# A change to a kernel

A Trainium2 kernel in raw Bass. Each change is traced through the code before it is run; then its result is given, and at the end why.

## The inputs

From the reference program:

~~~python
kernel_name = 'mk_sandwich_d1_jaxref_r4_3a0c24'
~~~

The reference program's inputs, by name, type and shape:

~~~text
L0_attn_x: float32 [16, 1024, 256]
L0_attn_Wq: float32 [256, 256]
L0_attn_Wk: float32 [256, 256]
L0_attn_Wv: float32 [256, 256]
L0_attn_Wo: float32 [256, 256]
L0_attn_lambda_q1: float32 [8]
L0_attn_lambda_k1: float32 [8]
L0_attn_lambda_q2: float32 [8]
L0_attn_lambda_k2: float32 [8]
L0_attn_subln_g: float32 [16]
L0_ffn_gate_w: float32 [32, 256]
L0_ffn_gate_b: float32 [32]
L0_ffn_w1: float32 [32, 257, 1024]
L0_ffn_w2: float32 [32, 1025, 256]
~~~

## The kernel

This version passes the check below. Parts that the changes do not touch are left out, as marked.

~~~python
import math
from contextlib import ExitStack
import numpy as np
import concourse.bass as bass
from concourse import mybir
F32 = mybir.dt.float32
BF16 = mybir.dt.bfloat16
ALU = mybir.AluOpType
ACT = mybir.ActivationFunctionType
AX = mybir.AxisListType
P = 128
S, D = 1024, 256
HEADS, HD = 16, 8
QKH = 2 * HEADS
VD = 2 * HD
EXPERTS, HIDDEN, TOPK = 32, 1024, 8
TILES = S // P
KC = D // P
HALF = S // 2
PARTS = 3
PAIR = 2
STACK_BUFS = 4
QUAD = 4
PRODUCTS = 6 * HD
SCORE_ROW, TRY_ROW = 0, 64
# ... lines 26 to 30 left out
def stack_loads(queue, q_scr, k_scr, first_head, q_stack, k_stack, loaded):
    heads_q = q_scr[bass.ds(first_head, QUAD)].rearrange("h r d s -> (r d) h s")
    heads_k = k_scr[bass.ds(first_head, QUAD)].rearrange("h r d s -> (r d) h s")
    for first_row in (SCORE_ROW, TRY_ROW):
        row = first_row
        for parts in (3, 2, 1):
            rows = parts * HD
            queue.dma_start(q_stack[row:row + rows].rearrange("r pair c s -> r (pair c) s"),
                            heads_q[0:rows]).then_inc(loaded, 16)
# ... lines 40 to 47 left out
def hinted(nc, eng, first, end, slot=None):
    head = {} if slot is None else {eng.engine: slot}
    return nc.Fori(first, end, engines=(eng.engine,), hint_back_edge=True, head_slot=head)
class Build:
    def __init__(self, nc, io, batches, ctx):
        self.nc, self.io, self.B = nc, io, batches
        def shared(name, shape):
            return ctx.enter_context(nc.sbuf_tensor(name, shape, F32))
# ... lines 56 to 71 left out
    def project(self):
        nc, io, B = self.nc, self.io, self.B
        CHUNKS = 2 * KC
        RING = CHUNKS
        pairs = B // 2
        with ExitStack() as ctx:
            def sb(name, shape, dt=F32):
                return ctx.enter_context(nc.sbuf_tensor("pr_" + name, shape, dt))
            def sem(name):
                return ctx.enter_context(nc.semaphore("pr_" + name))
# ... lines 82 to 85 left out
            eps, minus_half, zeros = sb("eps", [P, TILES]), sb("minus_half", [P, TILES]), sb("zeros", [P, TILES])
# ... lines 87 to 94 left out
            parts = sb("parts", [P, RING, PARTS, S], BF16)
# ... lines 96 to 100 left out
            ones_set, stacks_loaded = sem("ones_set"), sem("stacks_loaded")
# ... lines 102 to 110 left out
            dve_step, pool_step, passed = sem("dve_step"), sem("pool_step"), sem("passed")
# ... lines 112 to 114 left out
            def batches(eng, slot, drain):
# ... lines 116 to 121 left out
                if pairs > 2:
                    with hinted(nc, eng, 1, pairs - 1) as i:
# ... lines 124 to 128 left out
            def _(sp):
# ... lines 130 to 137 left out
                for h in range(P // VD):
                    sp.dma_start(self.gain[h * VD:(h + 1) * VD], io["subln_g"].rearrange("(d o) -> d o", o=1)).then_inc(
# ... lines 140 to 147 left out
                sp.wait_ge(ones_set, 1)
                row = SCORE_ROW + PRODUCTS
                sp.dma_start(self.k_stack[row:row + PARTS].rearrange("r u pair c s -> r (u pair c) s"),
                             ones[:].unsqueeze(1).to_broadcast([PARTS, QUAD * STACK_BUFS, S])).then_inc(later_loaded, 16)
# ... lines 152 to 154 left out
                def batch(n, u, more):
                    if more:
                        load(n + 3, 1 - u)
                    for ch in range(CHUNKS):
# ... lines 159 to 162 left out
                        for r in range(PARTS):
                            sp.dma_start(dst[:, r, side], parts[:, ch, r, :]).then_inc(parts_stored[ch], 16)
# ... lines 165 to 169 left out
                if pairs > 2:
                    with hinted(nc, sp, 0, pairs - 2) as i:
                        for u in range(2):
                            batch(2 * i + u, u, True)
                for n in range(B - 4, B):
# ... lines 175 to 177 left out
                    stack_loads(sp, self.q_scr, self.k_scr, QUAD * u, self.q_stack[:, u], self.k_stack[:, u], stacks_loaded)
# ... lines 179 to 186 left out
            def _(pool):
                nc.gpsimd.memset(eps[:], EPS).then_inc(pool_set, 1)
                nc.gpsimd.memset(minus_half[:], -0.5).then_inc(pool_set, 1)
                nc.gpsimd.memset(zeros[:], 0.0).then_inc(pool_set, 1)
                nc.gpsimd.memset(ones[:], 1.0).then_inc(ones_set, 1)
                pool.wait_ge(pool_set, 3)
                pool.wait_ge(ones_set, 1)
                pool.sem_inc(part3_done, 2)
                def scale(m):
# ... lines 196 to 198 left out
                    if not (isinstance(m, int) and m == 0):
# ... lines 200 to 204 left out
                    nc.gpsimd.tensor_tensor(bias[:], zeros[:], shift[:], ALU.subtract).then_inc(rstd_done, 1)
                def add(c, ch):
                    pool.wait_ge(products_done, c + 2 - ch % 2 + 2)
                    out = rotated[:, ch // 2, ch % 2]
                    nc.gpsimd.tensor_tensor(out, out, from_odd[:, ch % 2], ALU.add if ch % 2 else ALU.subtract).then_inc(
                        add_done, 1)
                def third_part(c, ch):
                    pool.wait_ge(part2_done, c + 1)
                    nc.gpsimd.tensor_tensor(parts[:, ch, 2], rest[:, ch % 2], parts[:, ch, 1], ALU.subtract).then_inc(
# ... lines 214 to 232 left out
            def _(act):
                act.sem_inc(t_copied, 2)
                act.sem_inc(v_copied, 2)
                for u in range(2):
                    act.sem_inc(v_stored[u], 16)
                for j in range(RING):
                    act.sem_inc(parts_stored[j], 16 * PARTS)
                def normalise(m, u):
                    act.wait_ge(rstd_done, m + 1)
                    if not (isinstance(m, int) and m == 0):
# ... lines 243 to 247 left out
                def copy_transposed(m, u, j):
# ... lines 249 to 251 left out
                    nc.scalar.copy(xn_t[:, u, j % KC, (j // KC) * HALF:(j // KC + 1) * HALF], ps_t[:, j % 2]).then_inc(
                        t_copied, 1)
                def first_part(c, n, ch):
                    act.wait_ge(add_done, c + 1 + 2)
                    act.wait_ge(parts_stored[ch], 16 * PARTS * (n + 1))
                    nc.scalar.copy(parts[:, ch, 0], rotated[:, ch // 2, ch % 2]).then_inc(part1_done, 1)
                def second_part(c, ch):
                    act.wait_ge(rest_done, c + 1 + 2)
                    nc.scalar.copy(parts[:, ch, 1], rest[:, ch % 2]).then_inc(part2_done, 1)
# ... lines 261 to 287 left out
            def _(dve):
                dve.sem_inc(products_done, 2)
                dve.sem_inc(add_done, 2)
                dve.sem_inc(rest_done, 2)
                def statistics(m, i, u):
                    dve.wait_ge(x_loaded[u], 16 * (i + 1))
                    if not (isinstance(m, int) and m == 0):
# ... lines 295 to 299 left out
                    if not (isinstance(m, int) and m == 0):
                        dve.wait_ge(rstd_done, m)
                    dve.sem_inc(passed, 1)
# ... lines 303 to 305 left out
                def leave_out(c, ch):
                    dve.wait_ge(part1_done, c + 1)
                    dve.wait_ge(part3_done, c - 1 + 2)
                    nc.vector.tensor_tensor(rest[:, ch % 2], rotated[:, ch // 2, ch % 2], parts[:, ch, 0], ALU.subtract).then_inc(
# ... lines 310 to 337 left out
            def _(pe):
                pe.sem_inc(v_done, 8)
# ... lines 340 to 348 left out
                def slot(n, i, u, ch, has, more, more2):
# ... lines 350 to 354 left out
                    for half in range(2):
                        for k in range(KC):
                            last = nc.tensor.matmul(
                                ps_q[:, ch % 2, half * HALF:(half + 1) * HALF], w[:, k, ch // KC, cols],
                                xn_t[:, u, k, half * HALF:(half + 1) * HALF], start=(k == 0), stop=(k == KC - 1))
# ... lines 360 to 372 left out
    def attend(self):
        nc, io, B = self.nc, self.io, self.B
        quads = B * QKH // QUAD
        BUFS = STACK_BUFS
        AHEAD = 1
        GROUPS = 2 * TILES
        LAG = 2
        HEAD = 14
        HALVES = 2 * 2 * GROUPS
        SLOTS = 3
        E_BUFS = 16
        E_GROUPS = E_BUFS // QUAD
        TRIES = QUAD * TILES
# ... lines 386 to 391 stand in the diff
            def sb(name, shape, dt=F32):
                return ctx.enter_context(nc.sbuf_tensor("at_" + name, shape, dt))
            def sem(name):
                return ctx.enter_context(nc.semaphore("at_" + name))
# ... lines 396 to 412 stand in the diff
            ps_m = ctx.enter_context(nc.psum_tensor("at_ps_m", [P, 2, S], F32))
            ps_o = ctx.enter_context(nc.psum_tensor("at_ps_o", [P, HALF], F32))
            lam_loaded, lam_dots, lam_exps = sem("lam_loaded"), sem("lam_dots"), sem("lam_exps")
            lam_done, lam_step, ones_set, largest_set = sem("lam_done"), sem("lam_step"), sem("ones_set"), sem("largest_set")
            stacks_loaded = [sem(f"stacks_loaded{u}") for u in range(BUFS)]
            rows_loaded = [[sem(f"rows_loaded{c}{u}") for u in range(BUFS)] for c in range(2)]
# ... lines 419 to 435 stand in the diff
                return {BUFS * HALVES - 2: 0, BUFS * HALVES - 1: 2}.get(at, at % SLOTS)
            def scores_since(u, j):
                return {0: 2, 1: 4, BUFS * HALVES - 2: 2, BUFS * HALVES - 1: 4}.get(HALVES * u + j, SLOTS)
            @block.sync
            def _(sp):
                for j, name in enumerate(("lambda_q1", "lambda_k1", "lambda_q2", "lambda_k2")):
                    sp.dma_start(lam_in[:, j], io[name].unsqueeze(0).to_broadcast([P, HD])).then_inc(lam_loaded, 16)
                def load_stacks(n, u):
                    stack_loads(sp, self.q_scr, self.k_scr, QUAD * n, q_stack[:, u], k_stack[:, u], stacks_loaded[u])
                def load_rows(n, u, c):
                    sp.wait_ge(split_done, 2 * n + c + 1)
                    maxima = self.max_scr[bass.ds(2 * n + c, 1)]
                    by_block = maxima.rearrange("o r pair (t g q) -> g (o pair t) r q", t=TILES, q=BLK)
                    for g in range(P // BLK):
                        sp.dma_start(by_block[g], parts[BLK * g:BLK * g + SIDE]).then_inc(max_stored, 16)
                    sp.wait_ge(max_stored, 16 * (P // BLK) * (2 * n + c + 1))
                    row = SCORE_ROW + PRODUCTS
                    sp.dma_start(q_stack[row:row + PARTS, u, :, c], maxima.rearrange("o r pair s -> (o r) pair s")).then_inc(
                        rows_loaded[c][u], 16)
                def load_v(n, u):
                    sp.dma_start(v[:, u, :, VD * TILES:2 * VD * TILES],
                                 self.v_scr[bass.ds(2 * n, 2)].rearrange("h p m -> p h m")).then_inc(v_loaded[u], 16)
                def move_totals(n, c):
                    sp.wait_ge(sums_read, 2 * n + c + 1 + 1)
                    sp.sem_inc(passed, 1)
                    sp.wait_ge(crossed_done, 2 * n + 2)
# ... lines 462 to 474 stand in the diff
                        load_v(n + AHEAD, (u + AHEAD) % BUFS)
                    move_totals(n, 0)
                def second_half(n, u, more, load):
                    if more:
                        load_rows(n + AHEAD, (u + AHEAD) % BUFS, 1)
                    move_totals(n, 1)
                    if load:
                        sp.wait_ge(scores_done, HALVES * (n + 1))
                        load_stacks(n + BUFS, u)
                sp.wait_ge(ones_set, ONES)
                for u in range(AHEAD):
                    load_v(u, u)
# ... lines 487 to 536 stand in the diff
                                            neg_lam[:].unsqueeze(2).to_broadcast([P, BLOCKS, VD]), ALU.mult).then_inc(pool_step, 1)
                    nc.gpsimd.tensor_tensor(both[:], s1_s2, s1_s2, ALU.mult).then_inc(pool_step, 1)
                    pool.wait_ge(pool_step, base + 1)
                    nc.gpsimd.tensor_tensor(attn[:], by_block[:, :, 0:VD], second[:], ALU.add).then_inc(pool_step, 1)
                    pool.wait_ge(pool_step, base + 2)
                    nc.gpsimd.tensor_tensor(both[:], both[:], sixteen_eps[:], ALU.mult).then_inc(pool_step, 1)
                    pool.wait_ge(pool_step, base + 3)
                    nc.gpsimd.tensor_tensor(square[:], attn[:], attn[:], ALU.mult).then_inc(pool_step, 1)
                    step = 5
                    width = VD // 2
                    while width:
                        pool.wait_ge(pool_step, base + step)
                        nc.gpsimd.tensor_tensor(square[:, :, 0:width], square[:, :, 0:width], square[:, :, width:2 * width],
                                                ALU.add).then_inc(pool_step, 1)
                        step, width = step + 1, width // 2
                    pool.wait_ge(pool_step, base + step)
                    nc.gpsimd.tensor_tensor(mean_eps[:], square[:, :, 0], both[:], ALU.add).then_inc(pool_step, 1)
# ... lines 554 to 580 stand in the diff
                nc.scalar.activation(lam_exp[:], lam_dot[:], ACT.Exp).then_inc(lam_exps, 1)
                act.sem_inc(exp_done, SLOTS)
                act.sem_inc(sums_read, 1)
                def exponentials(n, u, first, end):
                    for j in range(first, end):
                        act.wait_ge(scores_done, HALVES * n + j + 1)
                        if j % QUAD == 0:
                            act.wait_ge(sums_done, GROUPS * n + j // QUAD + 1 - E_GROUPS + E_GROUPS)
                        nc.scalar.activation(e[:, j % E_BUFS], ps_e[:, bank(u, j)], ACT.Exp,
                                             scale=SCALE).then_inc(exp_done, 1)
                def copy_sums(n, c):
                    act.wait_ge(sums_done, GROUPS * n + TILES * (c + 1) + E_GROUPS)
                    act.wait_ge(crossed_done, 2 * n + 2)
                    nc.scalar.copy(sums[:, c], ps_o[:]).then_inc(sums_read, 1)
                def turn(n, u, last):
                    exponentials(n, u, COPY_AT, HALVES // 2 + COPY_AT)
                    copy_sums(n, 0)
                    exponentials(n, u, HALVES // 2 + COPY_AT, HALVES)
                    if not last:
                        exponentials(n + 1, (u + 1) % BUFS, 0, COPY_AT)
                    copy_sums(n, 1)
                exponentials(0, 0, 0, COPY_AT)
                with hinted(nc, act, 0, loops, slot=ACT_HEAD) as i:
                    for u in range(BUFS):
                        turn(BUFS * i + u, u, False)
                for u in range(BUFS):
# ... lines 607 to 649 stand in the diff
                last.then_inc(lam_step, 1)
                dve.wait_ge(lam_step, 1)
                nc.vector.reduce_sum(lam_dot[:], lam_prod[:], AX.X).then_inc(lam_dots, 1)
                dve.wait_ge(lam_exps, 1)
# ... lines 654 to 670 stand in the diff
                for u in range(BUFS):
                    pe.sem_inc(stacks_loaded[u], 16 * STACK_DMAS)
                def score(n, u, j):
                    c, kt, pair, half = j // 32, j // QUAD % TILES, j // 2 % 2, j % 2
                    rows = slice(SCORE_ROW, SCORE_ROW + PRODUCTS + PARTS)
                    pe.wait_ge(exp_done, HALVES * n + j + 1 - scores_since(u, j) + SLOTS)
                    nc.tensor.matmul(ps_e[:, bank(u, j)],
                                     k_stack[rows, u, pair, c, kt * P:(kt + 1) * P],
                                     q_stack[rows, u, pair, c, half * HALF:(half + 1) * HALF],
                                     start=True, stop=True, tile_position=(SCORE_ROW, 0)).then_inc(scores_done, 1)
                def weighted_sums(i, u, g, columns):
# ... lines 682 to 687 left out
                    if columns.start == 0:
                        pe.wait_ge(exp_done, HALVES * n + QUAD * (g + 1) + SLOTS)
                    first = (0 if c else VD * TILES) + kt
                    for tile in range(QUAD):
                        last = nc.tensor.matmul(
                            ps_o[32 * tile:32 * tile + 32, columns],
                            v[:, u, tile // 2, first:first + 2 * VD * TILES - kt:TILES],
                            e[:, (QUAD * g + tile) % E_BUFS, columns],
                            start=(kt == 0), stop=(kt == TILES - 1 and columns.stop == HALF), tile_position=(0, 32 * tile))
                    if columns.stop == HALF:
                        last.then_inc(sums_done, 1)
                def attempt(m, u, j, half):
                    c, pair, t = j // SIDE, j % SIDE // TILES, j % TILES
                    rows = slice(TRY_ROW, TRY_ROW + PRODUCTS)
                    if half == 0:
                        pe.wait_ge(max_done, TRIES * m + j + 1)
                    last = nc.tensor.matmul(ps_m[:, j % 2, half * HALF:(half + 1) * HALF],
                                            q_stack[rows, u, pair, c, t * P:(t + 1) * P],
                                            k_stack[rows, u, pair, c, half * HALF:(half + 1) * HALF],
                                            start=True, stop=True, tile_position=(TRY_ROW, 0))
                    if half == 1:
                        last.then_inc(tries_done, 1)
                def period(i, u, g, tries, last_quad=True, this_quad=True):
                    n = BUFS * i + u
                    i2, u2 = i + (u + AHEAD) // BUFS, (u + AHEAD) % BUFS
                    if g % TILES == 0 and this_quad:
                        pe.wait_ge(rows_loaded[g // TILES][u], 16 * (i + 1))
                    if g == 0 and tries:
                        pe.wait_ge(stacks_loaded[u2], 16 * STACK_DMAS * (i2 + 1))
                    for x in range(QUAD):
                        done = (g - LAG) % GROUPS
                        columns = {(0, False): slice(0, HALF // 2), (2, False): slice(HALF // 2, HALF),
                                   (2, True): slice(0, HALF)}.get((x, done % TILES == 0))
                        if columns is not None:
                            if g >= LAG and this_quad:
                                weighted_sums(i, u, done, columns)
                            elif g < LAG and last_quad:
                                weighted_sums(i - (u == 0), (u - 1) % BUFS, done, columns)
                        if this_quad:
                            score(n, u, QUAD * g + x)
                        if tries:
                            attempt(n + AHEAD, u2, 2 * g + x // 2, x % 2)
                for u in range(AHEAD):
                    pe.wait_ge(stacks_loaded[u], 16 * STACK_DMAS)
                    for j in range(TRIES):
                        for half in range(2):
                            attempt(u, u, j, half)
                for g in range(HEAD):
                    period(0, 0, g, True, last_quad=False)
                def turn(i, u, tries, next_tries, next_quad):
                    for g in range(HEAD, GROUPS):
                        period(i, u, g, tries)
                    for g in range(HEAD if next_quad else LAG):
                        period(i + (u + 1) // BUFS, (u + 1) % BUFS, g, next_tries, this_quad=next_quad)
                with hinted(nc, pe, 0, loops, slot=PE_HEAD) as i:
                    for u in range(BUFS):
                        turn(i, u, True, True, True)
                for u in range(BUFS):
                    turn(loops, u, u < BUFS - AHEAD, u + 1 < BUFS - AHEAD, u + 1 < BUFS)
    def route(self):
# ... lines 748 to 753 left out
        SIDE = TILES // 2
        TRANSPOSES, MERGES = 4, 3
        TURN_USES = TURN * TRANSPOSES + 2 * MERGES
        with ExitStack() as ctx:
            def sb(name, shape, dt=F32):
                return ctx.enter_context(nc.sbuf_tensor("ro_" + name, shape, dt))
            def sem(name):
                return ctx.enter_context(nc.semaphore("ro_" + name))
            ident, wo_in, gain, gate_w, gate_b = self.ident, self.wo_in, self.gain, self.gate_w, self.gate_b
            wo = sb("wo", [P, KC, D])
            eps, minus_half, zeros = sb("eps", [P, TILES]), sb("minus_half", [P, TILES]), sb("zeros", [P, TILES])
# ... lines 765 to 781 left out
            ps_t = ctx.enter_context(nc.psum_tensor("ro_ps_t", [P, 2, HALF], F32))
# ... lines 783 to 788 left out
            logits_done, logits_read, max_done, weights_done = (sem("logits_done"), sem("logits_read"), sem("max_done"),
# ... lines 790 to 793 left out
            passed, pe_passed = sem("passed"), sem("pe_passed")
            x = io["x"].rearrange("b (t p) d -> b p t d", p=P)
            block = ctx.enter_context(nc.Block())
            def rounds(eng, one):
                for u in range(TURN):
                    one(0, u, True, u >= 1, u >= 2, False)
                if turns > 1:
                    with hinted(nc, eng, 1, turns) as i:
# ... lines 802 to 805 left out
            def uses_before(i, u):
                if isinstance(i, int) and i == 0:
                    return TRANSPOSES * max(0, u - 2)
                in_turn = TRANSPOSES * u + MERGES * (u // 2)
                if isinstance(i, int) and i == turns:
                    in_turn = (0, TRANSPOSES, 2 * TRANSPOSES + MERGES, 2 * TRANSPOSES + MERGES)[u]
                return TURN_USES * i - 2 * TRANSPOSES - 2 * MERGES + in_turn
            def bank(i, u, use):
                return (use + (0 if isinstance(i, int) and i == 0 else u // 2 * MERGES)) % 2
            @block.sync
            def _(sp):
# ... lines 817 to 820 left out
                def one(i, u, y, norm, turn, gate, more=True):
# ... lines 822 to 845 left out
                if turns > 2:
                    with hinted(nc, sp, 1, turns - 1) as i:
# ... lines 848 to 860 left out
            def _(pool):
                nc.gpsimd.memset(eps[:], EPS).then_inc(pool_set, 1)
                nc.gpsimd.memset(minus_half[:], -0.5).then_inc(pool_set, 1)
                nc.gpsimd.memset(zeros[:], 0.0).then_inc(pool_set, 1)
                nc.gpsimd.memset(merged_t[:], 0.0).then_inc(pool_set, 1)
                pool.wait_ge(pool_set, 4)
                for u in range(2):
                    pool.sem_inc(x1_stored[u], 16)
                def one(i, u, y, norm, turn, gate):
                    n = TURN * i + u
                    steps = 7 * n - 1 if norm else 0
                    def scale(side, links):
                        tiles = slice(side * SIDE, (side + 1) * SIDE)
# ... lines 874 to 882 left out
                        nc.gpsimd.tensor_tensor(y_bias[:, tiles], zeros[:, tiles], y_shift[:, tiles], ALU.subtract).then_inc(
                            y_rstd_done, 1)
                    if y:
                        scale(0, steps)
                        steps = steps + 3
                    if norm:
                        pool.wait_ge(x_var_done, n)
                        nc.gpsimd.tensor_tensor(x_var[:], x_mv[:, :, 1], eps[:], ALU.add).then_inc(pool_step, 1)
                        pool.wait_ge(pool_step, steps + 1)
                        nc.gpsimd.tensor_tensor(x_rstd[:], x_var[:], minus_half[:], ALU.pow).then_inc(x_rstd_done, 1)
                        steps = steps + 1
                    if y:
                        scale(1, steps)
                        pool.wait_ge(x_loaded[u % 2], 16 * (2 * i + u // 2 + 1))
                        for side in range(2):
                            tiles = slice(side * SIDE, (side + 1) * SIDE)
# ... lines 899 to 903 left out
            def _(act):
                act.wait_ge(pool_set, 4)
                act.sem_inc(t_copied, 2)
                act.sem_inc(z_done, 2)
                def one(i, u, y, norm, turn, gate):
# ... lines 909 to 911 left out
                    end = TRANSPOSES if turn else 0
                    def norm_y(side):
                        act.wait_ge(y_rstd_done, 2 * n + side + 1)
                        for t in range(side * SIDE, (side + 1) * SIDE):
# ... lines 916 to 921 left out
                    if turn:
                        if not (isinstance(i, int) and i == 0):
                            act.wait_ge(logits_done, 2 * i - 1 + u // 2)
                        for j in range(TRANSPOSES):
                            act.wait_ge(t_done, use + j + 1)
                            nc.scalar.copy(xn_t[:, u % 2, j % KC, (j // KC) * HALF:(j // KC + 1) * HALF],
# ... lines 928 to 940 left out
                    if gate and u % 2 == 0:
                        act.wait_ge(max_done, q + 1)
# ... lines 943 to 946 left out
            def _(dve):
                nc.vector.tensor_scalar(wo[:].rearrange("p k n -> p (k n)"), wo_in[:].rearrange("p k n -> p (k n)"),
                                        gain[:], math.sqrt(VD) * (1.0 - LAMBDA_INIT), ALU.mult, ALU.mult).then_inc(wo_done, 1)
                for j in range(2):
                    dve.sem_inc(picked_stored[j], 16)
                def one(i, u, y, norm, turn, gate):
# ... lines 953 to 955 left out
                    def y_statistics(side):
# ... lines 957 to 962 left out
                        dve.sem_inc(passed, 1)
# ... lines 964 to 979 left out
                    if norm:
# ... lines 981 to 986 left out
                        dve.sem_inc(passed, 1)
# ... lines 988 to 992 left out
                    if gate and u % 2 == 0:
# ... lines 994 to 996 left out
                        dve.sem_inc(passed, 1)
                        nc.vector.max(out=top[:], in_=logits[:]).then_inc(gate_step, 1)
                        dve.wait_ge(gate_step, 4 * q + 1)
                        nc.vector.tensor_scalar(neg_max[:], top[:, 0:1], -1.0, None, ALU.mult).then_inc(max_done, 1)
# ... lines 1001 to 1010 left out
            def _(pe):
                pe.wait_ge(wo_done, 1)
                def one(i, u, y, norm, turn, gate):
# ... lines 1014 to 1038 left out
                    if merge:
                        pe.wait_ge(picked_done, q + 1)
                        pe.wait_ge(t_copied, use + end + 1)
                        pe.sem_inc(pe_passed, 1)
# ... lines 1043 to 1067 left out
                    if merge:
                        pe.wait_ge(t_copied, use + end + 2 + 2)
                        pe.sem_inc(pe_passed, 1)
# ... lines 1071 to 1075 left out
    def experts(self):
        nc, io, B = self.nc, self.io, self.B
        merged_t = self.merged_t
        quads = EXPERTS // 4
        JC = HIDDEN // P
        with ExitStack() as ctx:
            def sb(name, shape, dt=F32):
                return ctx.enter_context(nc.sbuf_tensor("ex_" + name, shape, dt))
            def sem(name):
                return ctx.enter_context(nc.semaphore("ex_" + name))
# ... lines 1086 to 1128 left out
            def _(act):
                for u in range(2):
                    act.sem_inc(stored[u], 64)
# ... lines 1132 to 1142 left out
                for u in range(2):
                    act.wait_ge(stored[u], 64 * (quads // 2) + 64)
            @block.vector
            def _(dve):
                dve.sem_inc(o_copied, 1)
# ... lines 1148 to 1157 left out
            def _(pe):
                pe.sem_inc(h_done, 2)
                pe.sem_inc(o_done, 2)
                pe.sem_inc(t_done, 1)
                pe.sem_inc(w1_loaded[0], 64)
                pe.sem_inc(w2_loaded[0], 64)
# ... lines 1164 to 1197 left out
    def scatter(self):
        nc, io, B = self.nc, self.io, self.B
        BUFS = 4
        RING = 4
        SIDE = TILES // 2
        with ExitStack() as ctx:
            def sb(name, shape, dt=F32):
                return ctx.enter_context(nc.sbuf_tensor("sc_" + name, shape, dt))
            def sem(name):
                return ctx.enter_context(nc.semaphore("sc_" + name))
            eps, minus_half, zeros = sb("eps", [P, SIDE]), sb("minus_half", [P, SIDE]), sb("zeros", [P, SIDE])
# ... lines 1209 to 1219 left out
            out_done = [sem("out_done0"), sem("out_done1")]
            stored = [sem(f"stored{u}") for u in range(BUFS)]
            dve_step, pool_step, passed = sem("dve_step"), sem("pool_step"), sem("passed")
# ... lines 1223 to 1240 left out
            def _(sp):
# ... lines 1242 to 1247 left out
                def store(n, u):
                    for half in range(2):
                        sp.wait_ge(out_done[half], 2 * (n + 1))
                    sp.dma_start(dst[bass.ds(n, 1)].rearrange("o p t d -> (o p) t d"), out[:, u]).then_inc(stored[u], 16)
# ... lines 1252 to 1264 left out
            def _(pool):
                nc.gpsimd.memset(eps[:], EPS).then_inc(pool_set, 1)
                nc.gpsimd.memset(minus_half[:], -0.5).then_inc(pool_set, 1)
                nc.gpsimd.memset(zeros[:], 0.0).then_inc(pool_set, 1)
# ... lines 1269 to 1272 left out
                def scale(m, k):
# ... lines 1274 to 1281 left out
                    nc.gpsimd.tensor_tensor(bias[:, r], zeros[:], shift[:], ALU.subtract).then_inc(rstd_done, 1)
# ... lines 1283 to 1291 left out
            def _(act):
                act.sem_inc(z_done, RING)
                for u in range(BUFS):
                    act.sem_inc(x1_loaded[u], 16)
                for u in range(BUFS):
                    act.sem_inc(stored[u], 16)
# ... lines 1298 to 1308 left out
            def _(dve):
                nc.vector.memset(expert_out[EXPERTS:P // 2], 0.0).then_inc(cleared[0], 1)
                nc.vector.memset(picked[EXPERTS:P // 2], 0.0).then_inc(cleared[0], 1)
                def statistics(m, k):
                    if not (isinstance(m, int) and m == 0):
                        dve.wait_ge(var_done, m)
                    for t in range(SIDE):
                        dve.wait_ge(y_done, SIDE * m + t + 2 - t % 2)
# ... lines 1317 to 1319 left out
                    dve.sem_inc(passed, 1)
# ... lines 1321 to 1390 left out
~~~

## The check

Each version is built for the chip and then run in the instruction-level simulator with its race detector on. The run must end, and the outputs must be finite and agree with the reference within bounds. A version can fail by a data race, a semaphore race, a deadlock, NaN or inf, wrong values, a read of memory that it has not written, or a refusal by the build. The simulator fills memory that was never written with NaN and refuses most reads of bytes that still belong to an earlier tile.

## Change 1, to the kernel above

~~~diff
--- before.py
+++ after.py
@@ -386,6 +386,7 @@
         SIDE = TRIES // 2
         BLK = 32
         BLOCKS = HALF // BLK
+        OUT_COL, LARGEST_COL, TURN_COLS = HALF + BLK, HALF + BLK + HALF // 2, HALF + BLK + HALF // 2 + BLK
         loops = quads // BUFS - 1
         PE_HEAD, ACT_HEAD, DVE_HEAD = 200, 144, 192
         with ExitStack() as ctx:
@@ -396,17 +397,19 @@
             q_stack, k_stack = self.q_stack, self.k_stack
             v = sb("v", [P, BUFS, 2, 3 * VD * TILES])
             e = sb("e", [P, E_BUFS, HALF])
-            largest, largest_t = sb("largest", [P, 2, 2, BLK]), sb("largest_t", [P, BLK])
+            upright, turned = sb("upright", [P, TURN_COLS]), sb("turned", [P, TURN_COLS])
+            largest1, largest1_t = sb("largest1", [P, BLK]), sb("largest1_t", [P, BLK])
             zeros, negated, rest = sb("zeros", [P, BLK]), sb("negated", [P, BLK]), sb("rest", [P, BLK])
             parts = sb("parts", [P, PARTS, BLK], BF16)
             sums, totals = sb("sums", [P, 2, HALF]), sb("totals", [P, 2, BLK])
-            crossed, crossed_t = sb("crossed", [P, HALF + BLK]), sb("crossed_t", [P, HALF + BLK])
             second, both = sb("second", [P, BLOCKS, VD]), sb("both", [P, BLOCKS])
-            attn_t = sb("attn_t", [P, BLOCKS // 2, 2, VD])
             attn, square = sb("attn", [P, BLOCKS, VD]), sb("square", [P, BLOCKS, VD])
             mean_eps, rms = sb("mean_eps", [P, BLOCKS]), sb("rms", [P, BLOCKS])
             sixteen_eps, minus_half = sb("sixteen_eps", [P, BLOCKS]), sb("minus_half", [P, BLOCKS])
-            out = sb("out", [P, 2, HALF // 2])
+            crossed, crossed_t = upright[:, 0:OUT_COL], turned[:, 0:OUT_COL]
+            attn_t = upright[:, OUT_COL:LARGEST_COL].rearrange("p (b s v) -> p b s v", s=2, v=VD)
+            out = turned[:, OUT_COL:LARGEST_COL]
+            largest0, largest0_t = upright[:, LARGEST_COL:], turned[:, LARGEST_COL:]
             lam_in, lam_prod = sb("lam_in", [P, 4, HD]), sb("lam_prod", [P, 2, HD])
             lam_dot, lam_exp, neg_lam = sb("lam_dot", [P, 2]), sb("lam_exp", [P, 2]), sb("neg_lam", [P, 1])
             ps_e = ctx.enter_context(nc.psum_tensor("at_ps_e", [P, SLOTS, HALF], F32))
@@ -419,17 +422,17 @@
             v_loaded = [sem(f"v_loaded{u}") for u in range(BUFS)]
             scores_done, exp_done, sums_done, sums_read = (sem("scores_done"), sem("exp_done"), sem("sums_done"),
                                                            sem("sums_read"))
-            tries_done, max_done, max_turned, split_done = (sem("tries_done"), sem("max_done"), sem("max_turned"),
-                                                            sem("split_done"))
-            max_stored, attn_done, out_done = sem("max_stored"), sem("attn_done"), sem("out_done")
-            out_stored, pool_step = [sem("out_stored0"), sem("out_stored1")], sem("pool_step")
-            ONES = 6
+            tries_done, max_done, max1_turned, split_done = (sem("tries_done"), sem("max_done"), sem("max1_turned"),
+                                                             sem("split_done"))
+            max_stored, attn_done, all_turned = sem("max_stored"), sem("attn_done"), sem("all_turned")
+            out_stored, pool_step = sem("out_stored"), sem("pool_step")
+            ONES = 7
             SPLIT_STEPS, FINISH_STEPS = 4, 11
-            DVE_HEAD_PERIODS, TURN_SUMS, TURN_OUT = 12, 5, 11
+            DVE_HEAD_PERIODS = 12
             COPY_AT = QUAD * LAG - 1
             TOTAL_DMAS = 2 * QUAD
-            passed = sem("passed")
-            crossed_done, totals_moved, sums_turned = sem("crossed_done"), sem("totals_moved"), sem("sums_turned")
+            passed, pool_passed, dve_passed = sem("passed"), sem("pool_passed"), sem("dve_passed")
+            crossed_done, totals_moved = sem("crossed_done"), sem("totals_moved")
             block = ctx.enter_context(nc.Block())
             def bank(u, j):
                 at = HALVES * u + j
@@ -462,13 +465,13 @@
                     for g in range(QUAD):
                         row = 32 * g + (0 if c else VD)
                         sp.dma_start(totals[32 * g:32 * g + BLOCKS, c], sums[row:row + 1, c]).then_inc(totals_moved, 16)
-                def store(n, u):
-                    sp.wait_ge(out_done, n + 1)
+                def store(n):
+                    sp.wait_ge(all_turned, n + 4)
                     for g in range(QUAD):
                         rows = self.attn_scr[bass.ds(2 * VD * n + VD * (g // 2), VD)]
                         columns = rows[:, (g % 2) * HALF:(g % 2 + 1) * HALF]
                         sp.dma_start(columns.rearrange("v (s c) -> s v c", s=2),
-                                     out[32 * g:32 * g + 32, u % 2]).then_inc(out_stored[u % 2], 16)
+                                     out[32 * g:32 * g + 32]).then_inc(out_stored, 16)
                 def first_half(n, u, more):
                     if more:
                         load_rows(n + AHEAD, (u + AHEAD) % BUFS, 0)
@@ -487,50 +490,54 @@
                     for c in range(2):
                         load_rows(u, u, c)
                 first_half(0, 0, True)
-                with hinted(nc, sp, 0, loops) as i:
-                    for u in range(BUFS):
-                        n = BUFS * i + u
-                        second_half(n, u, True, True)
-                        first_half(n + 1, (u + 1) % BUFS, True)
-                        store(n, u)
-                for u in range(BUFS):
-                    n = BUFS * loops + u
-                    second_half(n, u, u < BUFS - AHEAD, False)
-                    if u + 1 < BUFS:
-                        first_half(n + 1, u + 1, u + 1 < BUFS - AHEAD)
-                    store(n, u)
-                for u in range(2):
-                    sp.wait_ge(out_stored[u], 16 * QUAD * (1 + quads // 2))
+                second_half(0, 0, True, True)
+                first_half(1, 1, True)
+                with hinted(nc, sp, 0, loops - 1) as i:
+                    for k in range(1, BUFS + 1):
+                        n = BUFS * i + k
+                        second_half(n, k % BUFS, True, True)
+                        first_half(n + 1, (k + 1) % BUFS, True)
+                        store(n - 1)
+                for n in range(BUFS * (loops - 1) + 1, quads):
+                    second_half(n, n % BUFS, n + AHEAD < quads, n + BUFS < quads)
+                    if n + 1 < quads:
+                        first_half(n + 1, (n + 1) % BUFS, n + 1 + AHEAD < quads)
+                    store(n - 1)
+                store(quads - 1)
+                sp.wait_ge(out_stored, 16 * QUAD * (3 + quads))
             @block.gpsimd
             def _(pool):
                 nc.gpsimd.memset(v[:, :, :, 0:VD * TILES], 1.0).then_inc(ones_set, 1)
                 nc.gpsimd.memset(v[:, :, :, 2 * VD * TILES:], 1.0).then_inc(ones_set, 1)
                 nc.gpsimd.memset(totals[:], 1.0).then_inc(ones_set, 1)
+                nc.gpsimd.memset(upright[:, 0:LARGEST_COL], 0.0).then_inc(ones_set, 1)
                 pool.sem_inc(crossed_done, 2)
                 nc.gpsimd.memset(zeros[:], 0.0).then_inc(ones_set, 1)
                 nc.gpsimd.memset(sixteen_eps[:], VD * EPS).then_inc(ones_set, 1)
                 nc.gpsimd.memset(minus_half[:], -0.5).then_inc(ones_set, 1)
                 pool.wait_ge(ones_set, ONES)
-                def split(h, base):
-                    pool.wait_ge(max_turned, h + 1)
-                    nc.gpsimd.tensor_tensor(negated[:], zeros[:], largest_t[:], ALU.subtract).then_inc(pool_step, 1)
-                    if not (isinstance(h, int) and h == 0):
-                        pool.wait_ge(max_stored, 16 * (P // BLK) * h)
-                    nc.gpsimd.tensor_tensor(parts[:, 0], zeros[:], largest_t[:], ALU.subtract).then_inc(pool_step, 1)
+                def split(m, c, base):
+                    pool.wait_ge(max1_turned if c else all_turned, m + 1)
+                    maxima = (largest1_t if c else largest0_t)
+                    nc.gpsimd.tensor_tensor(negated[:], zeros[:], maxima[:], ALU.subtract).then_inc(pool_step, 1)
+                    if not (isinstance(m, int) and m == 0 and c == 0):
+                        pool.wait_ge(max_stored, 16 * (P // BLK) * (2 * m + c))
+                    nc.gpsimd.tensor_tensor(parts[:, 0], zeros[:], maxima[:], ALU.subtract).then_inc(pool_step, 1)
                     pool.wait_ge(pool_step, base + 2)
                     nc.gpsimd.tensor_tensor(rest[:], negated[:], parts[:, 0], ALU.subtract).then_inc(pool_step, 1)
                     pool.wait_ge(pool_step, base + 3)
                     nc.gpsimd.tensor_tensor(parts[:, 1], rest[:], zeros[:], ALU.add).then_inc(pool_step, 1)
                     pool.wait_ge(pool_step, base + 4)
                     nc.gpsimd.tensor_tensor(parts[:, 2], rest[:], parts[:, 1], ALU.subtract).then_inc(split_done, 1)
-                def finish(n, base):
+                def cross(n):
                     pool.wait_ge(sums_read, 2 * n + 2 + 1)
-                    if not (isinstance(n, int) and n == 0):
-                        pool.wait_ge(sums_turned, n)
+                    pool.sem_inc(pool_passed, 1)
+                    pool.wait_ge(all_turned, n + 2)
                     nc.gpsimd.tensor_tensor(crossed[:, 0:HALF], sums[:, 0], sums[:, 1], ALU.mult).then_inc(crossed_done, 1)
                     pool.wait_ge(totals_moved, 16 * TOTAL_DMAS * (n + 1))
                     nc.gpsimd.tensor_tensor(crossed[:, HALF:], totals[:, 0], totals[:, 1], ALU.mult).then_inc(crossed_done, 1)
-                    pool.wait_ge(sums_turned, n + 1)
+                def finish(n, base):
+                    pool.wait_ge(all_turned, n + 3)
                     by_block = crossed_t[:, 0:HALF].rearrange("p (b v) -> p b v", v=2 * VD)
                     s1_s2 = crossed_t[:, HALF:HALF + BLOCKS]
                     nc.gpsimd.tensor_tensor(second[:], by_block[:, :, VD:],
@@ -554,27 +561,27 @@
                     pool.wait_ge(pool_step, base + step + 1)
                     nc.gpsimd.tensor_tensor(rms[:], mean_eps[:], minus_half[:], ALU.pow).then_inc(pool_step, 1)
                     pool.wait_ge(pool_step, base + step + 2)
-                    nc.gpsimd.tensor_tensor(attn_t[:].rearrange("p b s v -> p s b v"),
+                    nc.gpsimd.tensor_tensor(attn_t.rearrange("p b s v -> p s b v"),
                                             attn[:].rearrange("p (s b) v -> p s b v", s=2),
                                             rms[:].rearrange("p (s b) -> p s b", s=2).unsqueeze(3).to_broadcast(
                                                 [P, 2, BLOCKS // 2, VD]),
                                             ALU.mult).then_inc(attn_done, 1)
-                def turn(n, rows, base):
-                    if rows:
-                        for c in range(2):
-                            split(2 * (n + AHEAD) + c, base)
-                            base = base + SPLIT_STEPS
-                    finish(n, base)
-                for h in range(2 * AHEAD):
-                    split(h, SPLIT_STEPS * h)
+                def turn(n, base):
+                    cross(n - 1)
+                    split(n + AHEAD, 0, base)
+                    finish(n - 1, base + SPLIT_STEPS)
+                    split(n + AHEAD, 1, base + SPLIT_STEPS + FINISH_STEPS)
+                for m in range(2):
+                    for c in range(2):
+                        split(m, c, SPLIT_STEPS * (2 * m + c))
                 pool.wait_ge(lam_done, 1)
-                start, steps = 2 * AHEAD * SPLIT_STEPS, 2 * SPLIT_STEPS + FINISH_STEPS
-                with hinted(nc, pool, 0, loops) as i:
-                    for u in range(BUFS):
-                        turn(BUFS * i + u, True, start + steps * (BUFS * i + u))
-                for u in range(BUFS):
-                    n = BUFS * loops + u
-                    turn(n, u < BUFS - AHEAD, start + steps * n - 2 * SPLIT_STEPS * max(0, u - (BUFS - AHEAD)))
+                start, steps, each = 4 * SPLIT_STEPS, 2 * SPLIT_STEPS + FINISH_STEPS, 3
+                with hinted(nc, pool, 0, (quads - 2) // each) as i:
+                    for k in range(each):
+                        turn(each * i + k + 1, start + steps * (each * i + k))
+                for n in (quads - 2, quads - 1):
+                    cross(n)
+                    finish(n, start + steps * (quads - 2) + FINISH_STEPS * (n - quads + 2))
             @block.scalar
             def _(act):
                 act.wait_ge(lam_dots, 1)
@@ -607,43 +614,53 @@
                     turn(BUFS * loops + u, u, u == BUFS - 1)
             @block.vector
             def _(dve):
-                nc.vector.memset(largest[:], 0.0).then_inc(largest_set, 1)
-                dve.wait_ge(largest_set, 1)
+                nc.vector.memset(largest0, 0.0).then_inc(largest_set, 1)
+                nc.vector.memset(largest1[:], 0.0).then_inc(largest_set, 1)
+                dve.wait_ge(largest_set, 2)
                 dve.sem_inc(max_done, 2)
-                for u in range(2):
-                    dve.sem_inc(out_stored[u], 16 * QUAD)
-                def maximum(m, u, j):
+                dve.sem_inc(attn_done, 2)
+                dve.sem_inc(out_stored, 16 * QUAD * 3)
+                def maximum(m, j):
                     dve.wait_ge(tries_done, TRIES * m + j + 1)
-                    nc.vector.reduce_max(largest[:, u % 2, j // SIDE, j % SIDE:j % SIDE + 1], ps_m[:, j % 2], AX.X).then_inc(max_done, 1)
-                def turn_maxima(m, u, c):
-                    dve.wait_ge(max_done, TRIES * m + SIDE * (c + 1) + 2)
-                    if not (isinstance(m, int) and m == 0 and c == 0):
-                        dve.wait_ge(split_done, 2 * m + c)
-                    nc.vector.transpose(largest_t[:], largest[:, u % 2, c]).then_inc(max_turned, 1)
-                def turn_sums(n):
-                    dve.wait_ge(crossed_done, 2 * (n + 1) + 2)
-                    nc.vector.transpose(crossed_t[:], crossed[:]).then_inc(sums_turned, 1)
-                def turn_out(n, u):
+                    maxima = (largest1 if j // SIDE else largest0)
+                    nc.vector.reduce_max(maxima[:, j % SIDE:j % SIDE + 1], ps_m[:, j % 2], AX.X).then_inc(max_done, 1)
+                def turn_maxima1(m):
+                    dve.wait_ge(max_done, TRIES * (m + 1) + 2)
+                    if not (isinstance(m, int) and m == 0):
+                        dve.wait_ge(split_done, 2 * m)
+                    nc.vector.transpose(largest1_t[:], largest1[:]).then_inc(max1_turned, 1)
+                def turn_all(n, tries):
+                    if tries:
+                        dve.wait_ge(max_done, TRIES * (n + 1) + SIDE + 2)
+                        dve.sem_inc(dve_passed, 1)
+                        dve.wait_ge(split_done, 2 * n + 1)
+                    dve.sem_inc(dve_passed, 1)
+                    dve.wait_ge(crossed_done, 2 * n + 2)
+                    dve.sem_inc(dve_passed, 1)
                     dve.wait_ge(attn_done, n + 1)
-                    dve.wait_ge(out_stored[u % 2], 16 * QUAD * ((n + 2 - u % 2) // 2))
-                    nc.vector.transpose(out[:, u % 2], attn_t[:].rearrange("p b s v -> p (b s v)")).then_inc(out_done, 1)
-                def period(n, u, g, tries, rows=True, last_quad=True, this_quad=True):
+                    dve.sem_inc(dve_passed, 1)
+                    dve.wait_ge(out_stored, 16 * QUAD * (n + 1))
+                    nc.vector.transpose(turned[:], upright[:]).then_inc(all_turned, 1)
+                def period(n, g, tries, rows=True):
+                    if g == 0 and tries:
+                        dve.wait_ge(all_turned, n + 1)
+                    if g == TILES and tries:
+                        dve.wait_ge(max1_turned, n + 1)
                     if tries:
-                        maximum(n + AHEAD, u + AHEAD, 2 * g)
+                        maximum(n + AHEAD, 2 * g)
                     if g == 0 and rows:
-                        turn_maxima(n, u, 1)
-                    if g == TILES and tries:
-                        turn_maxima(n + 1, u + 1, 0)
-                    if g == TURN_SUMS and last_quad:
-                        turn_sums(n - 1)
-                    if g == TURN_OUT and last_quad:
-                        turn_out(n - 1, u - 1)
+                        turn_maxima1(n)
+                    if g == TILES:
+                        turn_all(n, tries)
                     if tries:
-                        maximum(n + AHEAD, u + AHEAD, 2 * g + 1)
+                        maximum(n + AHEAD, 2 * g + 1)
+                dve.wait_ge(ones_set, ONES)
                 for j in range(TRIES):
-                    maximum(0, 0, j)
-                    if j % SIDE == SIDE - 1:
-                        turn_maxima(0, 0, j // SIDE)
+                    maximum(0, j)
+                    if j == SIDE - 1:
+                        dve.wait_ge(max_done, SIDE + 2)
+                        nc.vector.transpose(largest0_t, largest0).then_inc(all_turned, 1)
+                turn_maxima1(0)
                 dve.wait_ge(lam_loaded, 64)
                 for j in range(2):
                     last = nc.vector.tensor_tensor(lam_prod[:, j], lam_in[:, 2 * j], lam_in[:, 2 * j + 1], ALU.mult)
@@ -654,17 +671,18 @@
                 nc.vector.tensor_scalar(neg_lam[:], lam_exp[:, 1:2], lam_exp[:, 0:1], -LAMBDA_INIT, ALU.subtract,
                                         ALU.add).then_inc(lam_done, 1)
                 for g in range(DVE_HEAD_PERIODS):
-                    period(0, 0, g, True, rows=False, last_quad=False)
-                def turn(n, u, tries, next_tries, rows):
+                    period(0, g, True, rows=False)
+                def turn(n, tries, next_tries, rows):
                     for g in range(DVE_HEAD_PERIODS, GROUPS):
-                        period(n, u, g, tries, rows)
+                        period(n, g, tries)
                     for g in range(DVE_HEAD_PERIODS):
-                        period(n + 1, u + 1, g, next_tries, rows)
+                        period(n + 1, g, next_tries, rows)
                 with hinted(nc, dve, 0, loops, slot=DVE_HEAD) as i:
                     for u in range(BUFS):
-                        turn(BUFS * i + u, u, True, True, True)
-                for u in range(BUFS):
-                    turn(BUFS * loops + u, u, u < BUFS - AHEAD, u + 1 < BUFS - AHEAD, u < BUFS - AHEAD)
+                        turn(BUFS * i + u, True, True, True)
+                for n in range(BUFS * loops, quads):
+                    turn(n, n + AHEAD < quads, n + 1 + AHEAD < quads, n + AHEAD < quads)
+                turn_all(quads + 1, False)
             @block.tensor
             def _(pe):
                 pe.sem_inc(sums_done, E_GROUPS)
~~~

### Trace

1. The diff, in order.
 - Column constants: `OUT_COL` = 512+32 = 544, `LARGEST_COL` = 800, `TURN_COLS` = 832.
 - Buffers: `upright` and `turned` hold `crossed`/`crossed_t`, `attn_t`/`out` and `largest0`/`largest0_t`. `largest1` and `largest1_t` stay separate.
 - Semaphores: `max_turned`, `sums_turned` and `out_done` give way to `max1_turned` and `all_turned`. `out_stored` becomes one semaphore, and `ONES` goes from 6 to 7.
 - SP: `store(n)` waits on `all_turned`. One turn is peeled and the loop is shifted.
 - Pool: extra memset of `upright`, `split(m, c, base)`, `finish` divided into `cross` and `finish`, a loop of three turns per trip.
 - DVE: `turn_maxima1`, `turn_all`, a changed `period`, and a final `turn_all(quads + 1, False)`.

2. Space and shape. The old buffers took, in fp32 columns, 128+32 (largest) + 544·2 (crossed) + 256 (attn_t) + 512 (out) = 2016. The new ones take 832·2 + 32·2 = 1728, so the total shrinks. 832 = 26·32, so the block transpose divides evenly. Blocks 0–16, 17–24 and 25 match the three regions, and none straddles a border. The operands are fp32 in SBUF, as for the transposes already there.

3. First values. `memset(upright[:, 0:LARGEST_COL], 0.0)` covers `crossed` and `attn_t`, and DVE clears `largest0`. The memsets on `ones_set` are v twice, totals, upright, zeros, sixteen_eps and minus_half, which is 7. DVE executes `dve.wait_ge(ones_set, ONES)` before it reads. The first full transpose therefore meets no unwritten columns.

4. What does `all_turned` count? The early transpose of `largest0` gives 1, and `turn_all(0)` to `turn_all(k)` bring it to k+2. `turn_all(n)` must carry crossed of n-1, attn of n-2 and the first-half maxima of n+1.
 - `cross(n)` waits n+2, so `turn_all(n)` has read crossed n-1.
 - `finish(n)` waits n+3, so `turn_all(n+1)` has delivered crossed n.
 - `store(n)` waits n+4, so `turn_all(n+2)` has delivered attn n.
 - `split(m, 0)` waits m+1, so `turn_all(m-1)` has delivered maxima m.
 All four agree with the pipeline.

5. Do the overwrites race? `turn_all(n)` waits `attn_done` n+1. With the initial 2, that means finish(0..n-2), so `crossed_t` of n-2 has been consumed. It waits `split_done` 2n+1, so split(n,0) has read `largest0_t`. `out_stored` at 64(n+1), with 192 given at the start, means stores 0..n-3 have landed. `out` then holds attn n-3, which is safe to replace. Writes to `largest0` restart at g = 0 after `dve.wait_ge(all_turned, n + 1)`, and `largest1` at g = 8 after `max1_turned`. These close. DMA completion is taken only at full multiples of 64 from four DMAs, and the next store is issued only after a `turn_all` that waited for the store before the previous one.
 Correction on that last point: `store(n-1)` needs `turn_all(n+1)`, which waits 64(n+2), that is stores 0..n-2. All previous stores have therefore completed, and the count is unambiguous.

6. Does the steady state cycle? Take SP at n = 5: `second_half(5)`, `first_half(6)`, `store(4)`. The store waits `all_turned` 8, which is `turn_all(6)`.
 - `turn_all(6)` needs `crossed_done` 14, which is cross(5). cross(5) needs `totals_moved` 128·6, and both halves for 5 were issued before the store.
 - It needs `split_done` 13, which is split(6,0). Pool does that in turn(5) after `cross(4)`, and it waits only for `turn_all(5)`.
 - Before cross(5), Pool passes finish(4) (`all_turned` 7, `turn_all(5)`) and split(6,1). split(6,1) needs `max1_turned` 7, given at DVE period(6,0), and `max_stored` for load_rows(6,0), done in `first_half(5)`.
 - PE's period(6,8) needs rows of 6, c = 1. `second_half(5)` loads them before `store(4)`.
 - The tries for 7 need stack 7, loaded in `second_half(3)`.
 No cycle appears in the middle.

7. First trips. `turn_all(0, True)` needs `max_done` 32+16+2, `split_done` 1, `crossed_done` 2 (`pool.sem_inc(crossed_done, 2)`), `attn_done` 1 of 2, and `out_stored` 64 of 192. All can be met. Pool's split(1,0) waits `all_turned` 2, just after it. `turn_all(1)` needs `crossed_done` 4, from cross(0) in Pool's turn(1). cross(0) waits for `all_turned` 2. The start closes.

8. Pool's loop count. Turns 1..quads-2 are taken three at a time: `(quads - 2) // each`. quads is 8·B and the value of B is not in the printed lines. For B = 4 or 16, quads-2 is 30 or 126 and divides by 3. For B = 8 it would leave two turns out. This stays open, and the next steps assume the favourable case.
 `pool_step`: four splits give 16, each turn gives 4+11+4 = 19, and the tail starts at 16+19(quads-2). That matches.

9. The DVE tail. `turn(n)` runs periods 12..15 of n and 0..11 of n+1, so it calls `turn_all(n+1)` at g = 8. The head calls `turn_all(0)`, and turns 0..quads-1 call `turn_all(1)` to `turn_all(quads)`. Then comes `turn_all(quads + 1, False)`. It is needed, since `store(quads - 1)` waits quads+3 and attn of quads-1 has no other transpose.
 Can each of its waits be met?
 - `tries` False skips `max_done` and `split_done`.
 - `attn_done` quads+2: initial 2 plus quads finishes, exactly reached.
 - `out_stored` 64(quads+2): 192 + 64(quads-1) from stores 0..quads-2, exactly reached.
 - `dve.wait_ge(crossed_done, 2 * n + 2)` with n = quads+1 asks for 2·quads+4.

10. How high can `crossed_done` go? Pool gives 2 at the start. `cross` carries two `.then_inc(crossed_done, 1)`. It is called as `cross(n - 1)` for turns 1..quads-2 (indices 0..quads-3), then for quads-2 and quads-1, which is quads calls. The total is 2 + 2·quads. SP and ACT only wait on this semaphore (`2 * n + 2`). The lines left out of the attention phase are the few in PE's `weighted_sums`, before its `exp_done` wait. The consistent per-turn counts checked in steps 6 and 7 leave no room for extra increments there.
 With quads = 32, the last `turn_all(33)` asks for 68 and the maximum is 66. With quads = 128 it asks for 260 and the maximum is 258. If Pool's loop dropped turns, the total would be lower still. The wait is outside `if tries:`, so nothing skips it.

11. Consequence. `turn_all(quads)` asks for 2·quads+2 and passes. DVE then stands for ever at the `crossed_done` wait of the last call. `all_turned` stops at quads+2, and SP stands at `store(quads - 1)`, which wants quads+3. Pool's `finish(quads - 1)` needs only quads+2, so it completes and adds nothing to `crossed_done`. The attention block cannot end.

12. Remaining places. `turn_maxima1(m)` runs once for each m in 0..quads-1: once before the head, then at g = 0 while `rows` holds. SP's loop covers n = 1..4(loops-1) and its tail runs to quads-1, with no gap. No earlier fault was found.

13. Weighing. The buffer sharing and the steady pipeline close. The drain call keeps a wait for a `cross(quads)` that never runs, two increments beyond all that exist. This is met on every schedule and for every B. The open question of division by 3 could only bring a stall sooner. The forecast is a hang at the end of attention, with DVE waiting on `crossed_done`.

Verdict before the run: it deadlocks (chance of passing: 4 in 100).

### Result

The version deadlocked.

~~~text
DeadlockException: Deadlock detected!
simulate(): machine quiescent with 5 timeline(s) still parked — deadlock:
  The program has branches, so an instruction said to be still to come may never run.
  Core 0: DVE is stuck at I-6035 (EventSemaphore, just before kernel.py:643): at_crossed_done (Sem169) is 258 and must be >= 260. Everything found on this core that adds to it has run; PL I-3130 (TensorTensor, kernel.py:538) is the last in program order.
  Core 0: ACT is stuck at I-9838 (EventSemaphore, just after kernel.py:601): barrier_Pool_Activation_PE_DVE_SP_release (Sem97) is 0 and must be >= 1. PL I-9847 (EventSemaphore, just before kernel.py:880) would add 4, but comes 1 instruction after I-9846, where PL is stuck; 3 more instructions would add to it.
  Core 0: PL is stuck at I-9846 (EventSemaphore, just before kernel.py:880): barrier_Pool_Activation_PE_DVE_SP_gather (Sem96) is 2 and must be >= 4. ACT I-11910 (Drain, just after kernel.py:956) would add 1, but comes 162 instructions after I-9838, where ACT is stuck; 13 more instructions would add to it.
  Core 0: PE is stuck at I-9840 (EventSemaphore, just before kernel.py:1042): barrier_Pool_Activation_PE_DVE_SP_release (Sem97) is 0 and must be >= 1. PL I-9847 (EventSemaphore, just before kernel.py:880) would add 4, but comes 1 instruction after I-9846, where PL is stuck; 3 more instructions would add to it.
  Core 0: SP is stuck at I-2731 (DMACopy, kernel.py:473): at_all_turned (Sem163) is 130 and must be >= 131. DVE I-6039 (StreamTranspose, kernel.py:643) would add 1, but comes 2 instructions after I-6035, where DVE is stuck.
~~~

## Trying a fix

Steps 9 to 11 found it: DVE's last call, `turn_all(quads + 1, False)`, waits for 260 on `at_crossed_done`, which ends at 258 with quads = 128. SP's 130 of 131 on `at_all_turned` follows. That call must transpose without asking for `cross(quads)`, which never runs.

~~~diff
--- before.py
+++ after.py
@@ -636,5 +636,6 @@
                         dve.wait_ge(split_done, 2 * n + 1)
                     dve.sem_inc(dve_passed, 1)
-                    dve.wait_ge(crossed_done, 2 * n + 2)
+                    if not (isinstance(n, int) and n > quads):
+                        dve.wait_ge(crossed_done, 2 * n + 2)
                     dve.sem_inc(dve_passed, 1)
                     dve.wait_ge(attn_done, n + 1)
~~~

Only the drain call loses the wait. `turn_all(quads)` has already waited for the final 258, so every write of `crossed` is ordered before the last transpose. Its `attn_done` and `out_stored` waits are met exactly and protect `attn_t`, `crossed_t` and `out`; it then brings `all_turned` to 131. The remaining risk is a wrong value or a race in a later phase that the hang hid, which looks small. Chance of passing: 88 in 100.

The patched version passed the check.

The run confirms that the attention block and all later phases end with correct values and no race found; the patched version was not run on a chip. The patch cures the fault: the drain call only drops a wait for a product nobody makes. No overlap and no part of the change is lost. `turn_all(quads)` rightly keeps its wait, since `cross(quads - 1)` does run.

## Why change 1 failed

The deciding rule is a count in the code: a wait above every increment that exists never passes. Before the change the stages had separate transposes. `turn_sums` waited on `crossed_done` only for products that Pool makes, and the last `turn_out` waited only on `attn_done` and `out_stored`. A chip would hang as well (not run); the Trainium skill's "Debugging Trainium Hangs" names unsatisfiable semaphore waits as a usual cause.

The trace in hindsight. The forecast was right, and steps 9 to 11 decided it. Recounted, one clause is false: step 6 says of `split(6,0)` that "it waits only for `turn_all(5)`", but `split` also waits for `max_stored` at 64·12. `load_rows(5,1)` in `second_half(4)` supplies that, before `store(4)`, so the step's conclusion stands. Step 10 leaned on left-out lines of `weighted_sums` when it said the counts "leave no room for extra increments there"; the message settles that none are missing from the total. Step 8 left B open; 128 quads give 126 turns, divisible by 3, so no turn is dropped. Pool reaching the barrier confirms that `finish(quads - 1)` completed, and the patched version's pass bears out that no further fault stood behind the hang.

To carry over. When several pipelined transposes are merged into one call with joint waits, count each wait of the extra drain call against all increments that exist, since a producer of an earlier pipeline stage may already have ended.
